# Reordered start-up schedule across all five engines: weight and x loads, first-group matmuls, rank-A and packing steps, gathers, and placement of the hi/lo splits

A Trainium2 kernel in raw Bass, reviewed for correctness before it was run.

## The reference

~~~python
import numpy as np
import jax
import jax.numpy as jnp
def _softmax(x, axis=-1):
    return jax.nn.softmax(x, axis=axis)
def _gelu(x):
    return jax.nn.gelu(x, approximate=True)
def _silu(x):
    return jax.nn.silu(x)
def _sigmoid(x):
    return jax.nn.sigmoid(x)
def _layernorm(x, axis=-1, eps=1e-05):
    m = jnp.mean(x, axis=axis, keepdims=True)
    v = jnp.var(x, axis=axis, keepdims=True)
    return (x - m) / jnp.sqrt(v + eps)
def _scatter_add(tgt, idx, src, axis=0):
    return tgt.at[idx].add(src)
def _segment_sum(src, seg, n):
    return jax.ops.segment_sum(src, seg, n)
kernel_name = 'mk_rec_standalone_d1_rec_r8_4a066f'
def setup_inputs(seed: int=0):
    np.random.seed(seed)
    _w = jnp.asarray
    def _rec_inputs():
        import jax
        import jax.numpy as jnp
        _rk = jax.random.key(seed)
        r_x = -0.000292821 + 1.00034 * jax.random.normal(jax.random.fold_in(_rk, 1), (2048, 1024), jnp.float32)
        r_user_indices = jax.random.randint(jax.random.fold_in(_rk, 2), (2048,), 1, 9999, jnp.int32)
        r_item_indices = jax.random.randint(jax.random.fold_in(_rk, 3), (2048,), 2, 9994, jnp.int32)
        return (r_x, r_user_indices, r_item_indices)
    r_x, r_user_indices, r_item_indices = _rec_inputs()
    def _L0_rec_setup():
        import jax, jax.numpy as jnp
        import numpy as np
        IN_F = 1024
        OUT_F = 1024
        R = 16
        NUM_USERS = 1250
        NUM_ITEMS = 1250
        BATCH = 512
        SCALING = 32.0 / 16.0
        key = jax.random.key(seed)
        ks = jax.random.split(key, 9)
        return {'x': jax.random.normal(ks[0], (BATCH, IN_F), dtype=jnp.float32), 'user_indices': jax.random.randint(ks[1], (BATCH,), 0, NUM_USERS, dtype=jnp.int32), 'item_indices': jax.random.randint(ks[2], (BATCH,), 0, NUM_ITEMS, dtype=jnp.int32), 'W_base': jax.random.normal(ks[3], (OUT_F, IN_F), dtype=jnp.float32) * 0.02, 'b_base': jax.random.normal(ks[4], (OUT_F,), dtype=jnp.float32) * 0.02, 'A': jax.random.normal(ks[5], (R, IN_F), dtype=jnp.float32) * 0.02, 'B_user': jax.random.normal(ks[6], (NUM_USERS, OUT_F, R), dtype=jnp.float32) * 0.02, 'B_item': jax.random.normal(ks[7], (NUM_ITEMS, OUT_F, R), dtype=jnp.float32) * 0.02, 'W_common': jax.random.normal(ks[8], (OUT_F, R), dtype=jnp.float32) * 0.02}
    _L0_rec_all = _L0_rec_setup()
    _L0_rec_in = {k: v for k, v in _L0_rec_all.items() if k in ('W_base', 'b_base', 'A', 'B_user', 'B_item', 'W_common')}
    del _L0_rec_all
    return {'r_x': r_x, 'r_user_indices': r_user_indices, 'r_item_indices': r_item_indices, 'L0_rec_W_base': _L0_rec_in['W_base'], 'L0_rec_b_base': _L0_rec_in['b_base'], 'L0_rec_A': _L0_rec_in['A'], 'L0_rec_B_user': _L0_rec_in['B_user'], 'L0_rec_B_item': _L0_rec_in['B_item'], 'L0_rec_W_common': _L0_rec_in['W_common']}
def reference(r_x, r_user_indices, r_item_indices, L0_rec_W_base, L0_rec_b_base, L0_rec_A, L0_rec_B_user, L0_rec_B_item, L0_rec_W_common):
    import jax
    import jax.numpy as jnp
    def _L0_rec_ref(x, user_indices, item_indices, W_base, b_base, A, B_user, B_item, W_common):
        import jax, jax.numpy as jnp
        import numpy as np
        IN_F = 1024
        OUT_F = 1024
        R = 16
        NUM_USERS = 1250
        NUM_ITEMS = 1250
        BATCH = 512
        SCALING = 32.0 / 16.0
        base = x @ W_base.T + b_base
        a = x @ A.T
        Bu = B_user[user_indices]
        Bi = B_item[item_indices]
        user_part = jnp.einsum('bor,br->bo', Bu, a)
        item_part = jnp.einsum('bor,br->bo', Bi, a)
        common_part = a @ W_common.T
        return base + SCALING * (user_part + item_part + common_part)
    y = _L0_rec_ref(r_x, r_user_indices, r_item_indices, L0_rec_W_base, L0_rec_b_base, L0_rec_A, L0_rec_B_user, L0_rec_B_item, L0_rec_W_common)
    return y
_drawn_inputs = setup_inputs
def setup_inputs(seed=0):
    import zlib
    import numpy as np
    out = dict(_drawn_inputs(seed))
    spreads = {}
    factors = {}
    for name, (base, spread) in spreads.items():
        noise = np.random.default_rng([zlib.crc32(name.encode()), seed]).standard_normal(out[name].shape)
        drawn = base * np.exp(spread * noise) if base else spread * noise
        out[name] = jnp.asarray(drawn.astype(out[name].dtype))
    for name, factor in factors.items():
        out[name] = (out[name] * factor).astype(out[name].dtype)
    return out
~~~

## The kernel before

This version passed the check below.

~~~python
from contextlib import ExitStack
import concourse.bass as bass
from concourse import mybir
P = 128
BATCH, IN_F, OUT_F, R = 2048, 1024, 1024, 16
ROWS = 1250
TABLES = 2
KC = IN_F // P
BANK = 512
HALVES = OUT_F // BANK
TILES = BATCH // P
GT = 3
GROUPS = -(-TILES // GT)
GS = GT * P
COLS = TILES * TABLES
GC = GT * TABLES
RB = 2
CHUNKS = R // RB
CHUNK = RB * OUT_F
SLOTS = 3
WSLOTS = 3
XH = KC // 2
ABSENT = float(1 << 16)
TABLE_CHUNKS = TABLES * ROWS * CHUNKS
INFO = 2 + 2 * R
LO = 64
NL = LO + TABLES * R
NC = LO + R + 1
CH = 2 * R + 1
def tiles_of(g):
    return range(g * GT, min((g + 1) * GT, TILES))
def samples_of(g):
    return len(tiles_of(g)) * P
def rec_kernel(nc, idx, x_t, w_t, a_t, bias, common_t, table, out):
    f32, f32r, i32 = mybir.dt.float32, mybir.dt.float32r, mybir.dt.int32
    ALU, ACT, AX = mybir.AluOpType, mybir.ActivationFunctionType, mybir.AxisListType
    table_chunks = table.rearrange("n (c k) -> (n c) k", c=CHUNKS)
    ctx = ExitStack()
    with ctx:
        def sb(name, shape, dt=f32):
            return ctx.enter_context(nc.sbuf_tensor(name, shape, dt))
        def pb(name, shape):
            return ctx.enter_context(nc.psum_tensor(name, shape, f32))
        def sem(name):
            return ctx.enter_context(nc.semaphore(name))
        w_hi = sb("w_hi", [P, KC, OUT_F], f32r)
        w_lo = sb("w_lo", [P, KC, OUT_F], f32r)
        x_raw = sb("x_raw", [P, 2, XH * GS])
        x_hi = sb("x_hi", [P, 2, KC, GS], f32r)
        x_lo = sb("x_lo", [P, 2, KC, GS], f32r)
        a_raw = sb("a_raw", [P, KC, R])
        a_hl = sb("a_hl", [P, KC, 2 * R], f32r)
        last_w = sb("last_w", [NL, OUT_F], f32r)
        common_w = sb("common_w", [NC, OUT_F], f32r)
        at_sb = sb("at_sb", [2 * R, GS])
        a_part = sb("a_part", [P, GT, R])
        a_all = sb("a_all", [P, TILES, R])
        a_split = sb("a_split", [P, GT, 2, R])
        low = sb("low", [P, GT, NL + NC])
        last_t = sb("last_t", [NL, 2, GS], f32r)
        common_a = sb("common_a", [NC, 2, GS], f32r)
        idx_i = sb("idx_i", [P, COLS], i32)
        row = sb("row", [P, COLS])
        wrap = sb("wrap", [P, COLS])
        in_mask = sb("in_mask", [P, GROUPS * GC])
        last_mask = sb("last_mask", [P, COLS])
        counts = sb("counts", [P, 2, GROUPS * GC])
        first = sb("first", [P, GROUPS, GC + 1])
        place = sb("place", [P, GROUPS * GC])
        info = sb("info", [P, TILES, TABLES, INFO], f32r)
        sample = sb("sample", [P, TILES])
        count_f = sb("count_f", [P, GS])
        ident = sb("ident", [P, P])
        onehot = sb("onehot", [P, GC, P], f32r)
        entry_row = sb("entry_row", [P, 2])
        entry_sample = sb("entry_sample", [P, GROUPS])
        entry_a = sb("entry_a", [P, 2 * R])
        a_entry = sb("a_entry", [P, R])
        first_chunk = sb("first_chunk", [P, 1])
        chunk_no = sb("chunk_no", [P, CHUNKS])
        fetch = sb("fetch", [P, 2, CHUNKS], i32)
        select = sb("select", [P, 2, GS], f32r)
        rows = sb("rows", [P, SLOTS, CHUNK])
        staging = sb("staging", [P, WSLOTS, OUT_F])
        out_sb = staging[:, 0:2, :]
        acc_sb = sb("acc", [P, OUT_F])
        acc = acc_sb[:, :]
        ones, below = acc_sb[:, 0:P], acc_sb[:, P:2 * P]
        last_raw = staging[0:NL, KC % WSLOTS, :]
        common_raw = staging[0:NC, (KC + 1) % WSLOTS, :]
        acc_hi = sb("acc_hi", [P, OUT_F], f32r)
        acc_lo = sb("acc_lo", [P, OUT_F], f32r)
        longest = sb("longest", [P, 1])
        longest_i = sb("longest_i", [P, 1], i32)
        over = sb("over", [P, COLS])
        over_chunk = sb("over_chunk", [P, COLS])
        over_fetch_all = x_raw[:, 0, 0:COLS * CHUNKS].bitcast(i32).rearrange("p (c k) -> p c k", k=CHUNKS)
        over_fetch = sb("over_fetch", [P, TABLES, CHUNKS], i32)
        over_a = sb("over_a", [P, TABLES, R])
        main_ps = [pb(f"main_ps{i}", [P, OUT_F]) for i in range(GT)]
        ps_a = pb("ps_a", [P, BANK])
        ps_b = pb("ps_b", [P, BANK])
        at_ps = ps_a[0:2 * R, 0:GS]
        common_ps = ps_a[0:NC, 0:GS]
        entry_row_ps = ps_a[:, GS:GS + 2]
        entry_a_ps = ps_a[:, GS:GS + 2 * R]
        a_ps = ps_b[:, 0:GT * 2 * R].rearrange("p (t r) -> p t r", r=2 * R)
        counts_ps = ps_b[:, 0:2 * COLS]
        last_ps = ps_b[0:NL, P:P + GS]
        idx_loaded, a_loaded = sem("idx_loaded"), sem("a_loaded")
        last_loaded, common_loaded = sem("last_loaded"), sem("common_loaded")
        x_loaded = [sem(f"x_loaded{i}") for i in range(2)]
        w_loaded = [sem(f"w_loaded{i}") for i in range(WSLOTS)]
        gathered = [sem(f"gathered{i}") for i in range(SLOTS)]
        stored = [sem(f"stored{i}") for i in range(2)]
        consts_ready, ones_made = sem("consts_ready"), sem("ones_made")
        rows_cleared, common_cleared = sem("rows_cleared"), sem("common_cleared")
        a_hi_done, x_hi_done, w_hi_done = sem("a_hi_done"), sem("x_hi_done"), sem("w_hi_done")
        at_copied, low_copied, shared_hi = sem("at_copied"), sem("low_copied"), sem("shared_hi")
        info_ready, common_spread = sem("info_ready"), sem("common_spread")
        acc_hi_done, evacuated = sem("acc_hi_done"), sem("evacuated")
        x_lo_done = [sem("x_lo_done_dve"), sem("x_lo_done_pool")]
        w_lo_done = [sem("w_lo_done_dve"), sem("w_lo_done_pool")]
        dve_step, a_lo_done = sem("dve_step"), sem("a_lo_done")
        in_mask_ready, counts_taken, onehot_ready = sem("in_mask_ready"), sem("counts_taken"), sem("onehot_ready")
        entry_row_taken, entry_a_taken = sem("entry_row_taken"), sem("entry_a_taken")
        fetch_ready, select_ready = sem("fetch_ready"), sem("select_ready")
        a_taken, a_split_ready, low_ready = sem("a_taken"), sem("a_split_ready"), sem("low_ready")
        rows_used, acc_lo_done, shared_ready = sem("rows_used"), sem("acc_lo_done"), sem("shared_ready")
        longest_ready = sem("longest_ready")
        counts_done, at_done, a_done = sem("counts_done"), sem("at_done"), sem("a_done")
        entry_row_done, entry_a_done, low_t_done = sem("entry_row_done"), sem("entry_a_done"), sem("low_t_done")
        x_used, tile_done = sem("x_used"), sem("tile_done")
        over_ready, over_used = sem("over_ready"), sem("over_used")
        over_gathered = [sem(f"over_gathered{i}") for i in range(2)]
        over_stored, over_cleared, over_turn = sem("over_stored"), sem("over_cleared"), sem("over_turn")
        CONSTS = 9
        def x_half(buf, g, half):
            return buf[:, g % 2, half * XH:(half + 1) * XH, 0:samples_of(g)]
        def x_raw_half(g, half):
            n = samples_of(g)
            return x_raw[:, half, 0:XH * n].rearrange("p (k b) -> p k b", b=n)
        def wait_x_lo(eng, g, half):
            eng.wait_ge(x_lo_done[half], g + 1)
        def wait_w_lo(eng, k):
            eng.wait_ge(w_lo_done[k % 2], k // 2 + 1)
        def make_x_lo(eng, g, half):
            eng.wait_ge(x_hi_done, 2 * g + half + 1)
            eng.tensor_tensor(x_half(x_lo, g, half), x_raw_half(g, half), x_half(x_hi, g, half).bitcast(f32),
                              ALU.subtract).then_inc(x_lo_done[half], 1)
        def make_w_lo(eng, k):
            eng.wait_ge(w_hi_done, k + 1)
            eng.tensor_tensor(w_lo[:, k, :], staging[:, k % WSLOTS, :], w_hi[:, k, :].bitcast(f32),
                              ALU.subtract).then_inc(w_lo_done[k % 2], 1)
        block = ctx.enter_context(nc.Block())
        @block.sync
        def _(sp):
            def load_x(g, half):
                if g >= 1:
                    wait_x_lo(sp, g - 1, half)
                n = samples_of(g)
                at = g * KC * GS + half * XH * n
                sp.dma_start(x_raw[:, half, 0:XH * n], x_t[:, at:at + XH * n]).then_inc(x_loaded[half], 16)
            def stage_free(n):
                if n >= WSLOTS:
                    wait_w_lo(sp, n - WSLOTS)
            def load_w(k):
                stage_free(k)
                sp.dma_start(staging[:, k % WSLOTS, :], w_t[:, k, :]).then_inc(w_loaded[k % WSLOTS], 16)
            sp.dma_start(idx_i[:, :], idx).then_inc(idx_loaded, 16)
            sp.dma_start(a_raw[:, :, :], a_t).then_inc(a_loaded, 16)
            load_x(0, 0)
            load_w(0)
            load_x(0, 1)
            for k in range(1, 6):
                load_w(k)
            load_x(1, 0)
            load_x(1, 1)
            for k in range(6, KC):
                load_w(k)
            stage_free(KC)
            for part in range(3):
                for tab in range(TABLES):
                    at = (part * TABLES + tab) * R
                    sp.dma_start(last_raw[at:at + R, :],
                                 table[(tab + 1) * ROWS - 1, :].rearrange("(r o) -> r o", r=R)).then_inc(last_loaded, 16)
            stage_free(KC + 1)
            for at in (0, R, LO):
                sp.dma_start(common_raw[at:at + R, :], common_t).then_inc(common_loaded, 16)
            for at in (2 * R, LO + R):
                sp.dma_start(common_raw[at:at + 1, :], bias).then_inc(common_loaded, 16)
            for t in range(TILES):
                if t % GT == 0 and t // GT + 2 < GROUPS:
                    load_x(t // GT + 2, 0)
                    load_x(t // GT + 2, 1)
                sp.wait_ge(evacuated, t + 1)
                sp.dma_start(out[t * P:(t + 1) * P, :], out_sb[:, t % 2, :]).then_inc(stored[t % 2], 16)
            for i in range(2):
                sp.wait_ge(stored[i], 16 * (TILES // 2))
        @block.gpsimd
        def _(pool):
            pool.memset(ones, 1.0).then_inc(ones_made, 1)
            pool.memset(in_mask[:, COLS:GROUPS * GC], 0.0).then_inc(consts_ready, 1)
            pool.memset(counts[:, :, :], 0.0).then_inc(consts_ready, 1)
            pool.memset(first[:, :, 0:1], 0.0).then_inc(consts_ready, 1)
            pool.iota(count_f[:, :], pattern=[[1, GS]], base=1, channel_multiplier=0,
                      allow_small_or_imprecise_dtypes=True).then_inc(consts_ready, 1)
            pool.iota(chunk_no[:, :], pattern=[[1, CHUNKS]], base=-CHUNKS, channel_multiplier=0,
                      allow_small_or_imprecise_dtypes=True).then_inc(consts_ready, 1)
            whole = TILES // GT * GT
            pool.iota(sample[:, 0:whole], pattern=[[0, whole // GT], [P, GT]], base=1, channel_multiplier=1,
                      allow_small_or_imprecise_dtypes=True).then_inc(consts_ready, 1)
            pool.iota(sample[:, whole:TILES], pattern=[[P, TILES - whole]], base=1, channel_multiplier=1,
                      allow_small_or_imprecise_dtypes=True).then_inc(consts_ready, 1)
            pool.wait_ge(ones_made, 1)
            pool.affine_select(out=below, in_=ones, compare_op=ALU.is_gt, fill=0.0, base=0,
                               pattern=[[1, P]], channel_multiplier=-1).then_inc(consts_ready, 1)
            pool.affine_select(out=ident[:, :], in_=ones, compare_op=ALU.is_equal, fill=0.0, base=0,
                               pattern=[[1, P]], channel_multiplier=-1).then_inc(consts_ready, 1)
            for s in range(SLOTS):
                pool.memset(rows[:, s, :], 0.0).then_inc(rows_cleared, 1)
            make_x_lo(pool, 0, 1)
            make_w_lo(pool, 1)
            pool.memset(common_w[:, :].bitcast(f32), 0.0).then_inc(common_cleared, 1)
            pool.memset(low[:, :, NL:NL + NC], 0.0).then_inc(common_cleared, 1)
            pool.wait_ge(common_cleared, 2)
            for bias_row in (2 * R, LO + R):
                pool.memset(low[:, :, NL + bias_row:NL + bias_row + 1], 1.0).then_inc(common_cleared, 1)
            pool.wait_ge(rows_cleared, SLOTS)
            def gather(g, chunks):
                pool.wait_ge(fetch_ready, g + 1)
                for c in chunks:
                    n = g * CHUNKS + c
                    if n >= SLOTS:
                        pool.wait_ge(rows_used, n - SLOTS + 1)
                    pool.indirect_dma_start(
                        out=rows[:, n % SLOTS, :], out_offset=None, in_=table_chunks,
                        in_offset=bass.IndirectOffsetOnAxis(ap=fetch[:, g % 2, c:c + 1], axis=0),
                        bounds_check=TABLE_CHUNKS - 1, oob_is_err=False).then_inc(gathered[n % SLOTS], 16)
            gather(0, range(SLOTS))
            make_w_lo(pool, 3)
            make_w_lo(pool, 5)
            make_x_lo(pool, 1, 1)
            gather(0, range(SLOTS, SLOTS + 1))
            make_w_lo(pool, 7)
            gather(0, range(SLOTS + 1, CHUNKS))
            gather(1, range(SLOTS))
            make_x_lo(pool, 2, 1)
            gather(1, range(SLOTS, CHUNKS))
            for g in range(2, GROUPS):
                gather(g, range(CHUNKS))
                if g + 1 < GROUPS:
                    make_x_lo(pool, g + 1, 1)
            pool.wait_ge(longest_ready, 1)
            for i in range(2):
                pool.wait_ge(stored[i], 16 * (TILES // 2))
            last_chunk = pool.to_reg(TABLE_CHUNKS - 1)
            with pool.If(pool.value_load(longest_i[0:1, 0:1], min_val=0, max_val=GC * P) > P):
                pool.sem_inc(over_turn, 1)
                with pool.Fori(0, TILES) as t:
                    pool.wait_ge(over_ready, t + 1)
                    pool.sem_inc(over_cleared, 1)
                    for n in range(TABLES * CHUNKS):
                        if n >= 2:
                            pool.wait_ge(over_used, t * (TABLES * CHUNKS) + n - 1)
                            pool.sem_inc(over_cleared, 1)
                        pool.indirect_dma_start(
                            out=rows[:, n % 2, :], out_offset=None, in_=table_chunks,
                            in_offset=bass.IndirectOffsetOnAxis(
                                ap=over_fetch[:, n // CHUNKS, n % CHUNKS:n % CHUNKS + 1], axis=0),
                            bounds_check=last_chunk, oob_is_err=False).then_inc(over_gathered[n % 2], 16)
                    pool.wait_ge(over_used, (t + 1) * (TABLES * CHUNKS))
                    pool.sem_inc(over_cleared, 1)
                    pool.dma_start(out[bass.ds(t * P, P), :], acc, accum_op=ALU.add).then_inc(over_stored, 16)
                    pool.wait_ge(over_stored, t * 16 + 16)
                    pool.sem_inc(over_turn, 1)
        @block.scalar
        def _(act):
            def make_x_hi(g, half):
                act.wait_ge(x_loaded[half], 16 * (g + 1))
                if g >= 2:
                    act.wait_ge(x_used, g - 1)
                act.activation(x_half(x_hi, g, half), x_raw_half(g, half), ACT.Copy).then_inc(x_hi_done, 1)
            def make_w_hi(k):
                act.wait_ge(w_loaded[k % WSLOTS], 16 * (k // WSLOTS + 1))
                act.activation(w_hi[:, k, :], staging[:, k % WSLOTS, :], ACT.Copy).then_inc(w_hi_done, 1)
            def copy_at(g):
                act.wait_ge(at_done, g + 1)
                if g >= 1:
                    act.wait_ge(a_done, g)
                n = samples_of(g)
                act.activation(at_sb[:, 0:n], at_ps[:, 0:n], ACT.Copy).then_inc(at_copied, 1)
            def spread_a(g):
                act.wait_ge(a_split_ready, 2 * (g + 1))
                ts, n = tiles_of(g), len(tiles_of(g))
                split = a_split[:, 0:n, :, :].rearrange("p t s r -> p t (s r)")
                act.activation(info[:, ts[0]:ts[-1] + 1, :, 2:INFO],
                               split.unsqueeze(2).broadcast_to([P, n, TABLES, 2 * R]), ACT.Copy).then_inc(info_ready, 1)
                if g == 0:
                    act.wait_ge(common_cleared, 4)
                else:
                    act.wait_ge(low_t_done, g)
                act.activation(low[:, 0:n, NL:NL + 2 * R], split, ACT.Copy).then_inc(common_spread, 1)
                act.activation(low[:, 0:n, NL + LO:NL + LO + R], a_split[:, 0:n, 0, :], ACT.Copy).then_inc(common_spread, 1)
            def copy_low(g):
                act.wait_ge(low_t_done, g + 1)
                if g >= 2:
                    act.wait_ge(tile_done, GT * (g - 1))
                n = samples_of(g)
                act.activation(last_t[:, g % 2, 0:n], last_ps[:, 0:n], ACT.Copy).then_inc(low_copied, 1)
                act.activation(common_a[:, g % 2, 0:n], common_ps[:, 0:n], ACT.Copy).then_inc(low_copied, 1)
            def make_acc_hi(g):
                act.wait_ge(rows_used, CHUNKS * (g + 1))
                if g >= 1:
                    act.wait_ge(tile_done, GT * g)
                act.activation(acc_hi[:, :], acc, ACT.Copy).then_inc(acc_hi_done, 1)
            def evacuate(t):
                act.wait_ge(tile_done, t + 1)
                if t >= 2:
                    act.wait_ge(stored[t % 2], 16 * (t // 2))
                act.activation(out_sb[:, t % 2, :], main_ps[t % GT][:, :], ACT.Copy).then_inc(evacuated, 1)
            act.wait_ge(a_loaded, 16)
            act.activation(a_hl[:, :, 0:R], a_raw[:, :, :], ACT.Copy, scale=2.0).then_inc(a_hi_done, 1)
            make_x_hi(0, 0)
            make_w_hi(0)
            make_x_hi(0, 1)
            make_w_hi(1)
            make_w_hi(2)
            copy_at(0)
            make_w_hi(3)
            spread_a(0)
            make_w_hi(4)
            make_w_hi(5)
            make_x_hi(1, 0)
            make_x_hi(1, 1)
            copy_low(0)
            make_w_hi(6)
            make_w_hi(7)
            act.wait_ge(last_loaded, 16 * 3 * TABLES)
            act.activation(last_w[:, :], last_raw, ACT.Copy).then_inc(shared_hi, 1)
            act.wait_ge(common_loaded, 16 * 5)
            act.activation(common_w[0:CH, :], common_raw[0:CH, :], ACT.Copy).then_inc(shared_hi, 1)
            act.activation(common_w[LO:NC, :], common_raw[LO:NC, :], ACT.Copy).then_inc(shared_hi, 1)
            copy_at(1)
            make_acc_hi(0)
            evacuate(0)
            spread_a(1)
            evacuate(1)
            evacuate(2)
            copy_low(1)
            make_x_hi(2, 0)
            make_x_hi(2, 1)
            copy_at(2)
            make_acc_hi(1)
            evacuate(3)
            evacuate(4)
            spread_a(2)
            copy_low(2)
            for g in range(2, GROUPS):
                t, more = g * GT, g + 1 < GROUPS
                if more:
                    make_x_hi(g + 1, 0)
                    make_x_hi(g + 1, 1)
                    copy_at(g + 1)
                evacuate(t - 1)
                make_acc_hi(g)
                if more:
                    spread_a(g + 1)
                evacuate(t)
                if more:
                    copy_low(g + 1)
                    evacuate(t + 1)
        @block.vector
        def _(dve):
            steps = [0]
            def link(ins):
                steps[0] += 1
                ins.then_inc(dve_step, 1)
                dve.wait_ge(dve_step, steps[0])
            def take_a(g):
                ts, n = tiles_of(g), len(tiles_of(g))
                t0, t1 = ts[0], ts[-1] + 1
                dve.wait_ge(a_done, g + 1)
                link(dve.tensor_copy(a_part[:, 0:n, :], a_ps[:, 0:n, 0:R]))
                dve.tensor_tensor(a_all[:, t0:t1, :], a_part[:, 0:n, :], a_ps[:, 0:n, R:2 * R],
                                  ALU.add).then_inc(a_taken, 1)
                dve.wait_ge(a_taken, g + 1)
                if g >= 1:
                    dve.wait_ge(common_spread, 2 * g)
                dve.tensor_copy(a_split[:, 0:n, 0, :].bitcast(f32r), a_all[:, t0:t1, :]).then_inc(a_split_ready, 1)
                dve.wait_ge(a_split_ready, 2 * g + 1)
                dve.tensor_tensor(a_split[:, 0:n, 1, :].bitcast(f32r), a_all[:, t0:t1, :], a_split[:, 0:n, 0, :],
                                  ALU.subtract).then_inc(a_split_ready, 1)
                dve.wait_ge(a_split_ready, 2 * (g + 1))
                if g >= 1:
                    dve.wait_ge(low_t_done, g)
                both = [P, n, TABLES, R]
                mask = last_mask[:, t0 * TABLES:t1 * TABLES].rearrange("p (t u) -> p t u", u=TABLES)
                mask = mask.unsqueeze(3).broadcast_to(both)
                for part, which in enumerate((0, 1, 0)):
                    masked = low[:, 0:n, part * TABLES * R:(part + 1) * TABLES * R]
                    dve.tensor_tensor(masked.rearrange("p t (u r) -> p t u r", u=TABLES),
                                      a_split[:, 0:n, which, :].unsqueeze(2).broadcast_to(both), mask,
                                      ALU.mult).then_inc(low_ready, 1)
            def make_onehot(g):
                if g >= 1:
                    dve.wait_ge(entry_a_done, g)
                n = len(tiles_of(g)) * TABLES
                dve.tensor_tensor(onehot[:, 0:n, :], count_f[:, 0:P].unsqueeze(1).broadcast_to([P, n, P]),
                                  place[:, g * GC:g * GC + n].unsqueeze(2).broadcast_to([P, n, P]),
                                  ALU.is_equal).then_inc(onehot_ready, 1)
            def take_rows(g):
                dve.wait_ge(entry_row_done, g + 1)
                dve.tensor_copy(entry_row[:, :], entry_row_ps).then_inc(entry_row_taken, 1)
                dve.wait_ge(entry_row_taken, g + 1)
                link(dve.tensor_copy(entry_sample[:, g:g + 1], entry_row[:, 0:1]))
                link(dve.tensor_scalar(first_chunk[:, :], entry_row[:, 1:2], 0.0, ABSENT, ALU.is_equal, ALU.mult))
                link(dve.tensor_scalar(first_chunk[:, :], first_chunk[:, :], entry_row[:, 1:2], float(CHUNKS),
                                       ALU.add, ALU.mult))
                dve.tensor_scalar(fetch[:, g % 2, :], chunk_no[:, :], first_chunk[:, 0:1], None,
                                  ALU.add).then_inc(fetch_ready, 1)
            def take_entries(g):
                dve.wait_ge(entry_a_done, g + 1)
                dve.tensor_copy(entry_a[:, :], entry_a_ps).then_inc(entry_a_taken, 1)
                dve.wait_ge(entry_a_taken, g + 1)
                link(dve.tensor_tensor(a_entry[:, :], entry_a[:, 0:R], entry_a[:, R:2 * R], ALU.add))
                if g >= 2:
                    dve.wait_ge(tile_done, GT * (g - 1))
                n = samples_of(g)
                dve.tensor_scalar(select[:, g % 2, 0:n], count_f[:, 0:n], entry_sample[:, g:g + 1], None,
                                  ALU.is_equal).then_inc(select_ready, 1)
            def multiply_rows(rows_r, a_r, start):
                if start:
                    return dve.tensor_scalar(acc, rows_r, a_r, None, ALU.mult)
                return dve.scalar_tensor_tensor(acc, rows_r, a_r, acc, ALU.mult, ALU.add)
            def row_products(g, chunks):
                for c in chunks:
                    n = g * CHUNKS + c
                    dve.wait_ge(gathered[n % SLOTS], 16 * (n // SLOTS + 1))
                    for j in range(RB):
                        r = c * RB + j
                        ins = multiply_rows(rows[:, n % SLOTS, j * OUT_F:(j + 1) * OUT_F], a_entry[:, r:r + 1], r == 0)
                        if j < RB - 1:
                            link(ins)
                    ins.then_inc(rows_used, 1)
                    dve.wait_ge(rows_used, n + 1)
            def make_acc_lo(g):
                if g >= 1:
                    dve.wait_ge(tile_done, GT * g)
                dve.wait_ge(acc_hi_done, g + 1)
                dve.tensor_tensor(acc_lo[:, :], acc, acc_hi[:, :].bitcast(f32), ALU.subtract).then_inc(acc_lo_done, 1)
                dve.wait_ge(acc_lo_done, g + 1)
            dve.wait_ge(a_hi_done, 1)
            dve.scalar_tensor_tensor(a_hl[:, :, R:2 * R], a_raw[:, :, :], 2.0, a_hl[:, :, 0:R].bitcast(f32),
                                     ALU.mult, ALU.subtract).then_inc(a_lo_done, 1)
            dve.wait_ge(idx_loaded, 16)
            link(dve.tensor_copy(row[:, :], idx_i[:, :]))
            link(dve.tensor_scalar(wrap[:, :], row[:, :], 0.0, float(ROWS), ALU.is_lt, ALU.mult))
            link(dve.tensor_tensor(row[:, :], row[:, :], wrap[:, :], ALU.add))
            link(dve.tensor_scalar(row[:, :], row[:, :], 0.0, float(ROWS - 1), ALU.max, ALU.min))
            dve.wait_ge(consts_ready, CONSTS)
            dve.tensor_scalar(in_mask[:, 0:COLS], row[:, :], float(ROWS - 1), None, ALU.is_lt).then_inc(in_mask_ready, 1)
            make_x_lo(dve, 0, 0)
            make_w_lo(dve, 0)
            link(dve.tensor_scalar(last_mask[:, :], row[:, :], float(ROWS - 1), None, ALU.is_ge))
            row_v = row[:, :].rearrange("p (t u) -> p t u", u=TABLES)
            for tab in range(TABLES):
                link(dve.tensor_scalar(row_v[:, :, tab], row_v[:, :, tab], float(tab * ROWS + 1), None, ALU.add))
            link(dve.tensor_copy(info[:, :, :, 1], row_v))
            link(dve.tensor_copy(info[:, :, :, 0], sample[:, :].unsqueeze(2).broadcast_to([P, TILES, TABLES])))
            dve.wait_ge(counts_done, 1)
            dve.tensor_copy(counts[:, :, 0:COLS], counts_ps.rearrange("p (s c) -> p s c", s=2)).then_inc(counts_taken, 1)
            dve.wait_ge(counts_taken, 1)
            total = counts[:, 1, :].rearrange("p (g j) -> p g j", j=GC)
            for j in range(GC):
                link(dve.tensor_tensor(first[:, :, j + 1], first[:, :, j], total[:, :, j], ALU.add))
            place_v = place[:, :].rearrange("p (g j) -> p g j", j=GC)
            link(dve.tensor_tensor(place_v, counts[:, 0, :].rearrange("p (g j) -> p g j", j=GC),
                                   first[:, :, 0:GC], ALU.add))
            dve.wait_ge(in_mask_ready, 1)
            link(dve.scalar_tensor_tensor(place[:, :], place[:, :], 1.0, in_mask[:, :], ALU.add, ALU.mult))
            make_onehot(0)
            make_w_lo(dve, 2)
            take_rows(0)
            take_a(0)
            make_w_lo(dve, 4)
            take_entries(0)
            make_onehot(1)
            row_products(0, range(0, 2))
            make_w_lo(dve, 6)
            make_x_lo(dve, 1, 0)
            row_products(0, range(2, 5))
            take_rows(1)
            row_products(0, range(5, CHUNKS))
            dve.wait_ge(shared_hi, 3)
            dve.tensor_tensor(last_w[LO:NL, :], last_raw[LO:NL, :], last_w[LO:NL, :].bitcast(f32),
                              ALU.subtract).then_inc(shared_ready, 1)
            dve.tensor_tensor(common_w[LO:NC, :], common_raw[LO:NC, :], common_w[LO:NC, :].bitcast(f32),
                              ALU.subtract).then_inc(shared_ready, 1)
            make_acc_lo(0)
            take_a(1)
            take_entries(1)
            make_onehot(2)
            row_products(1, range(0, 4))
            take_rows(2)
            make_x_lo(dve, 2, 0)
            row_products(1, range(4, CHUNKS))
            make_acc_lo(1)
            take_a(2)
            take_entries(2)
            for g in range(2, GROUPS):
                more = g + 1 < GROUPS
                if more:
                    make_onehot(g + 1)
                row_products(g, range(0, 4))
                if more:
                    take_rows(g + 1)
                row_products(g, range(4, CHUNKS))
                if more:
                    make_x_lo(dve, g + 1, 0)
                    take_a(g + 1)
                make_acc_lo(g)
                if more:
                    take_entries(g + 1)
            link(dve.tensor_reduce(longest[:, :], first[:, :, GC], axis=AX.X, op=ALU.max))
            dve.tensor_copy(longest_i[:, :], longest[:, :]).then_inc(longest_ready, 1)
            dve.wait_ge(longest_ready, 1)
            with dve.If(dve.value_load(longest_i[0:1, 0:1], min_val=0, max_val=GC * P) > P):
                link(dve.tensor_scalar(over[:, :], place[:, 0:COLS], float(P), None, ALU.is_gt))
                link(dve.tensor_scalar(over_chunk[:, :], over[:, :], -ABSENT, ABSENT, ALU.mult, ALU.add))
                link(dve.tensor_tensor(over_chunk[:, :], over_chunk[:, :], row[:, :], ALU.add))
                link(dve.tensor_scalar(over_chunk[:, :], over_chunk[:, :], float(CHUNKS), None, ALU.mult))
                link(dve.tensor_tensor(over_fetch_all[:, :, :],
                                       over_chunk[:, :].unsqueeze(2).broadcast_to([P, COLS, CHUNKS]),
                                       chunk_no[:, :].unsqueeze(1).broadcast_to([P, COLS, CHUNKS]), ALU.add))
                with dve.Fori(0, TILES) as t:
                    before = steps[0]
                    per_turn = TABLES + TABLES * (R - CHUNKS)
                    def turn_link(ins, n):
                        ins.then_inc(dve_step, 1)
                        dve.wait_ge(dve_step, t * per_turn + (before + n))
                    dve.wait_ge(over_turn, t + 1)
                    for tab in range(TABLES):
                        turn_link(dve.tensor_scalar(over_a[:, tab, :], a_all[:, bass.ds(t, 1), :].squeeze(1),
                                                    over[:, bass.ds(t * TABLES + tab, 1)], None, ALU.mult), tab + 1)
                    dve.tensor_copy(over_fetch[:, :, :],
                                    over_fetch_all[:, bass.ds(t * TABLES, TABLES), :]).then_inc(over_ready, 1)
                    links = TABLES
                    for n in range(TABLES * CHUNKS):
                        tab, c = divmod(n, CHUNKS)
                        dve.wait_ge(over_gathered[n % 2], t * (16 * TABLES * CHUNKS // 2) + 16 * (n // 2 + 1))
                        for j in range(RB):
                            r = c * RB + j
                            ins = multiply_rows(rows[:, n % 2, j * OUT_F:(j + 1) * OUT_F], over_a[:, tab, r:r + 1],
                                                n == 0 and j == 0)
                            if j < RB - 1:
                                links += 1
                                turn_link(ins, links)
                        ins.then_inc(over_used, 1)
                        dve.wait_ge(over_used, t * (TABLES * CHUNKS) + n + 1)
        @block.tensor
        def _(pe):
            def rank_a(g):
                wait_x_lo(pe, g, 0)
                wait_x_lo(pe, g, 1)
                pe.wait_ge(entry_row_taken, g + 1)
                if g >= 1:
                    pe.wait_ge(low_copied, 2 * g)
                n = samples_of(g)
                for k in range(KC):
                    pe.matmul(at_ps[:, 0:n], a_hl[:, k, :], x_hi[:, g % 2, k, 0:n], start=(k == 0), stop=False)
                    last = pe.matmul(at_ps[0:R, 0:n], a_hl[:, k, 0:R], x_lo[:, g % 2, k, 0:n], start=False,
                                     stop=(k == KC - 1))
                last.then_inc(at_done, 1)
            def transpose_a(g):
                pe.wait_ge(at_copied, g + 1)
                if g == 0:
                    pe.wait_ge(counts_taken, 1)
                else:
                    pe.wait_ge(low_copied, 2 * g)
                for j in range(len(tiles_of(g))):
                    last = pe.transpose(a_ps[:, j, :], at_sb[:, j * P:(j + 1) * P], ident[0:2 * R, 0:2 * R])
                last.then_inc(a_done, 1)
            def pack_rows(g):
                pe.wait_ge(onehot_ready, g + 1)
                if g >= 1:
                    pe.wait_ge(low_copied, 2 * g)
                cols = [(t, tab) for t in tiles_of(g) for tab in range(TABLES)]
                for c, (t, tab) in enumerate(cols):
                    last = pe.matmul(entry_row_ps, onehot[:, c, :], info[:, t, tab, 0:2], start=(c == 0),
                                     stop=(c == len(cols) - 1))
                last.then_inc(entry_row_done, 1)
            def pack_a(g):
                pe.wait_ge(info_ready, g + 1)
                pe.wait_ge(at_copied, g + 1)
                cols = [(t, tab) for t in tiles_of(g) for tab in range(TABLES)]
                for c, (t, tab) in enumerate(cols):
                    last = pe.matmul(entry_a_ps, onehot[:, c, :], info[:, t, tab, 2:INFO], start=(c == 0),
                                     stop=(c == len(cols) - 1))
                last.then_inc(entry_a_done, 1)
            def transpose_low(g):
                pe.wait_ge(low_ready, 3 * (g + 1))
                pe.wait_ge(common_spread, 2 * (g + 1))
                pe.wait_ge(entry_a_taken, g + 1)
                for j in range(len(tiles_of(g))):
                    to = slice(j * P, (j + 1) * P)
                    pe.transpose(last_ps[:, to], low[:, j, 0:NL], ident[:, :])
                    last = pe.transpose(common_ps[:, to], low[:, j, NL:NL + NC], ident[:, :])
                last.then_inc(low_t_done, 1)
            def base_step(t, half, k):
                g, j = divmod(t, GT)
                to = main_ps[t % GT][:, half * BANK:(half + 1) * BANK]
                b, o = slice(j * P, (j + 1) * P), slice(half * BANK, (half + 1) * BANK)
                pe.matmul(to, x_hi[:, g % 2, k, b], w_hi[:, k, o], start=(k == 0), stop=False)
                pe.matmul(to, x_hi[:, g % 2, k, b], w_lo[:, k, o], start=False, stop=False)
                return pe.matmul(to, x_lo[:, g % 2, k, b], w_hi[:, k, o], start=False, stop=False)
            def base(t, half):
                g = t // GT
                wait_x_lo(pe, g, 0)
                wait_x_lo(pe, g, 1)
                pe.wait_ge(evacuated, t - GT + 1)
                for k in range(KC):
                    last = base_step(t, half, k)
                if half == HALVES - 1 and t == tiles_of(g)[-1]:
                    last.then_inc(x_used, 1)
            def finish(t):
                g, j = divmod(t, GT)
                b = slice(j * P, (j + 1) * P)
                pe.wait_ge(shared_ready, 2)
                pe.wait_ge(low_copied, 2 * (g + 1))
                for half in range(HALVES):
                    o = slice(half * BANK, (half + 1) * BANK)
                    pe.matmul(main_ps[t % GT][:, o], last_t[:, g % 2, b], last_w[:, o], start=False, stop=False)
                    pe.matmul(main_ps[t % GT][:, o], common_a[:, g % 2, b], common_w[:, o], start=False, stop=False)
                pe.wait_ge(select_ready, g + 1)
                pe.wait_ge(acc_lo_done, g + 1)
                for half in range(HALVES):
                    o = slice(half * BANK, (half + 1) * BANK)
                    pe.matmul(main_ps[t % GT][:, o], select[:, g % 2, b], acc_hi[:, o], start=False, stop=False)
                    last = pe.matmul(main_ps[t % GT][:, o], select[:, g % 2, b], acc_lo[:, o], start=False, stop=True)
                last.then_inc(tile_done, 1)
            pe.wait_ge(consts_ready, CONSTS)
            pe.wait_ge(ones_made, 1)
            pe.wait_ge(in_mask_ready, 1)
            pe.matmul(counts_ps[:, 0:COLS], below, in_mask[:, 0:COLS], start=True, stop=True)
            pe.matmul(counts_ps[:, COLS:2 * COLS], ones, in_mask[:, 0:COLS], start=True,
                      stop=True).then_inc(counts_done, 1)
            for k in range(KC):
                wait_x_lo(pe, 0, k // XH)
                wait_w_lo(pe, k)
                for t in tiles_of(0):
                    for half in range(HALVES):
                        last = base_step(t, half, k)
                if k == KC - 1:
                    last.then_inc(x_used, 1)
                if k == 0:
                    pack_rows(0)
                elif k == 1:
                    pe.wait_ge(a_lo_done, 1)
                    rank_a(0)
                elif k == 2:
                    transpose_a(0)
                elif k == 3:
                    pack_a(0)
                elif k == 4:
                    transpose_low(0)
                elif k == 5:
                    pack_rows(1)
                elif k == 6:
                    rank_a(1)
            finish(0)
            transpose_a(1)
            base(3, 0)
            finish(1)
            pack_a(1)
            base(3, 1)
            finish(2)
            transpose_low(1)
            base(4, 0)
            pack_rows(2)
            base(4, 1)
            rank_a(2)
            base(5, 0)
            transpose_a(2)
            base(5, 1)
            finish(3)
            finish(4)
            pack_a(2)
            transpose_low(2)
            pack_rows(3)
            for g in range(2, GROUPS):
                t, more = g * GT, g + 1 < GROUPS
                base(t, 0)
                base(t, 1)
                if more:
                    rank_a(g + 1)
                finish(t - 1)
                if more:
                    transpose_a(g + 1)
                    base(t + 1, 0)
                    pack_a(g + 1)
                    base(t + 1, 1)
                finish(t)
                if more:
                    transpose_low(g + 1)
                    base(t + 2, 0)
                    if g + 2 < GROUPS:
                        pack_rows(g + 2)
                    base(t + 2, 1)
                    finish(t + 1)
def kernel(**inputs):
    import numpy as np
    import concourse.bacc as bacc
    from concourse.bass_utils import run_bass_kernel_spmd
    a = {k: np.asarray(v) for k, v in inputs.items()}
    idx = np.stack([a["r_user_indices"].reshape(TILES, P), a["r_item_indices"].reshape(TILES, P)], axis=-1)
    x = a["r_x"].reshape(BATCH, KC, P).transpose(2, 1, 0)
    x_t = np.concatenate([x[:, :, g * GS:g * GS + samples_of(g)].reshape(P, -1) for g in range(GROUPS)], axis=1)
    tables = np.concatenate([a["L0_rec_B_user"], a["L0_rec_B_item"]], axis=0).transpose(0, 2, 1)
    arrays = {
        "idx": idx.transpose(1, 0, 2).reshape(P, COLS),
        "x_t": x_t,
        "w_t": a["L0_rec_W_base"].reshape(OUT_F, KC, P).transpose(2, 1, 0),
        "a_t": a["L0_rec_A"].reshape(R, KC, P).transpose(2, 1, 0),
        "bias": a["L0_rec_b_base"].reshape(1, OUT_F),
        "common_t": a["L0_rec_W_common"].T,
        "table": tables.reshape(TABLES * ROWS, R * OUT_F),
    }
    arrays = {k: np.ascontiguousarray(v) for k, v in arrays.items()}
    nc = bacc.Bacc("TRN2", target_bir_lowering=False, num_devices=1)
    args = [nc.dram_tensor(k, v.shape, mybir.dt.from_np(v.dtype), kind="ExternalInput").ap() for k, v in arrays.items()]
    args.append(nc.dram_tensor("out", (BATCH, OUT_F), mybir.dt.float32, kind="ExternalOutput").ap())
    rec_kernel(nc, *args)
    return run_bass_kernel_spmd(nc, [arrays], core_ids=[0]).results[0]["out"]
~~~

## The change

The change reorders work so that the first group's low-rank path starts earlier. All eight weight chunks are streamed before group 1's x, and the PE interleaves rank, transpose and packing steps of group 0 between the first weight chunks through a small `first_group` helper. The hi/lo splits of later x groups move to points on ScalarE, VectorE and GpSimd where their operands should already be present. Arithmetic, buffers and semaphores stay the same; only program order per engine changes.

~~~diff
--- before.py
+++ after.py
@@ -171,14 +171,12 @@
             sp.dma_start(a_raw[:, :, :], a_t).then_inc(a_loaded, 16)
             load_x(0, 0)
             load_w(0)
             load_x(0, 1)
-            for k in range(1, 6):
+            for k in range(1, KC):
                 load_w(k)
             load_x(1, 0)
             load_x(1, 1)
-            for k in range(6, KC):
-                load_w(k)
             stage_free(KC)
             for part in range(3):
                 for tab in range(TABLES):
                     at = (part * TABLES + tab) * R
@@ -239,12 +237,13 @@
                         bounds_check=TABLE_CHUNKS - 1, oob_is_err=False).then_inc(gathered[n % SLOTS], 16)
             gather(0, range(SLOTS))
             make_w_lo(pool, 3)
             make_w_lo(pool, 5)
-            make_x_lo(pool, 1, 1)
             gather(0, range(SLOTS, SLOTS + 1))
             make_w_lo(pool, 7)
-            gather(0, range(SLOTS + 1, CHUNKS))
+            gather(0, range(SLOTS + 1, SLOTS + 2))
+            make_x_lo(pool, 1, 1)
+            gather(0, range(SLOTS + 2, CHUNKS))
             gather(1, range(SLOTS))
             make_x_lo(pool, 2, 1)
             gather(1, range(SLOTS, CHUNKS))
             for g in range(2, GROUPS):
@@ -329,14 +328,14 @@
             copy_at(0)
             make_w_hi(3)
             spread_a(0)
             make_w_hi(4)
+            copy_low(0)
             make_w_hi(5)
+            make_w_hi(6)
+            make_w_hi(7)
             make_x_hi(1, 0)
             make_x_hi(1, 1)
-            copy_low(0)
-            make_w_hi(6)
-            make_w_hi(7)
             act.wait_ge(last_loaded, 16 * 3 * TABLES)
             act.activation(last_w[:, :], last_raw, ACT.Copy).then_inc(shared_hi, 1)
             act.wait_ge(common_loaded, 16 * 5)
             act.activation(common_w[0:CH, :], common_raw[0:CH, :], ACT.Copy).then_inc(shared_hi, 1)
@@ -344,13 +343,13 @@
             copy_at(1)
             make_acc_hi(0)
             evacuate(0)
             spread_a(1)
+            make_x_hi(2, 0)
+            make_x_hi(2, 1)
             evacuate(1)
             evacuate(2)
             copy_low(1)
-            make_x_hi(2, 0)
-            make_x_hi(2, 1)
             copy_at(2)
             make_acc_hi(1)
             evacuate(3)
             evacuate(4)
@@ -487,12 +486,12 @@
             take_entries(0)
             make_onehot(1)
             row_products(0, range(0, 2))
             make_w_lo(dve, 6)
+            row_products(0, range(2, 4))
+            take_rows(1)
             make_x_lo(dve, 1, 0)
-            row_products(0, range(2, 5))
-            take_rows(1)
-            row_products(0, range(5, CHUNKS))
+            row_products(0, range(4, CHUNKS))
             dve.wait_ge(shared_hi, 3)
             dve.tensor_tensor(last_w[LO:NL, :], last_raw[LO:NL, :], last_w[LO:NL, :].bitcast(f32),
                               ALU.subtract).then_inc(shared_ready, 1)
             dve.tensor_tensor(common_w[LO:NC, :], common_raw[LO:NC, :], common_w[LO:NC, :].bitcast(f32),
@@ -501,10 +500,10 @@
             take_a(1)
             take_entries(1)
             make_onehot(2)
             row_products(1, range(0, 4))
+            make_x_lo(dve, 2, 0)
             take_rows(2)
-            make_x_lo(dve, 2, 0)
             row_products(1, range(4, CHUNKS))
             make_acc_lo(1)
             take_a(2)
             take_entries(2)
@@ -514,11 +513,13 @@
                     make_onehot(g + 1)
                 row_products(g, range(0, 4))
                 if more:
                     take_rows(g + 1)
-                row_products(g, range(4, CHUNKS))
+                row_products(g, range(4, CHUNKS - 1))
                 if more:
                     make_x_lo(dve, g + 1, 0)
+                row_products(g, range(CHUNKS - 1, CHUNKS))
+                if more:
                     take_a(g + 1)
                 make_acc_lo(g)
                 if more:
                     take_entries(g + 1)
@@ -644,31 +645,32 @@
             pe.wait_ge(in_mask_ready, 1)
             pe.matmul(counts_ps[:, 0:COLS], below, in_mask[:, 0:COLS], start=True, stop=True)
             pe.matmul(counts_ps[:, COLS:2 * COLS], ones, in_mask[:, 0:COLS], start=True,
                       stop=True).then_inc(counts_done, 1)
-            for k in range(KC):
+            def first_group(k, tiles):
                 wait_x_lo(pe, 0, k // XH)
                 wait_w_lo(pe, k)
-                for t in tiles_of(0):
+                for t in tiles:
                     for half in range(HALVES):
                         last = base_step(t, half, k)
-                if k == KC - 1:
-                    last.then_inc(x_used, 1)
-                if k == 0:
-                    pack_rows(0)
-                elif k == 1:
-                    pe.wait_ge(a_lo_done, 1)
-                    rank_a(0)
-                elif k == 2:
-                    transpose_a(0)
-                elif k == 3:
-                    pack_a(0)
-                elif k == 4:
-                    transpose_low(0)
-                elif k == 5:
-                    pack_rows(1)
-                elif k == 6:
-                    rank_a(1)
+                return last
+            first_group(0, range(0, 3))
+            pack_rows(0)
+            pe.wait_ge(a_lo_done, 1)
+            rank_a(0)
+            first_group(1, range(0, 1))
+            transpose_a(0)
+            first_group(1, range(1, 3))
+            pack_a(0)
+            first_group(2, range(0, 3))
+            transpose_low(0)
+            first_group(3, range(0, 3))
+            first_group(4, range(0, 3))
+            pack_rows(1)
+            first_group(5, range(0, 3))
+            first_group(6, range(0, 3))
+            rank_a(1)
+            first_group(7, range(0, 3)).then_inc(x_used, 1)
             finish(0)
             transpose_a(1)
             base(3, 0)
             finish(1)
~~~

## The check

The check is the build for the chip, then a run in the instruction-level simulator with its race detector on. The run must end, and the outputs must be finite and agree with the reference within bounds. The ways it can end:

A. it passes
B. a data race: two accesses to the same memory (SBUF, PSUM or DRAM) that nothing orders, a PSUM bank conflict among them
C. a semaphore race: a wait that different increments can meet, or an increment or clear that is not ordered with a wait and can change what the wait sees
D. deadlock or hang: instructions wait on each other for ever, whether the build finds the cycle, the simulator stops, or the run times out
E. NaN or inf turns up in an output or on the way
F. wrong values: finite, but they differ from the reference by more than the check allows
G. a read of memory that was never written or still holds another tile's data, or an access out of bounds
H. the build refuses the kernel: no space, an operand or instruction that the hardware rules do not allow, or a check of the builder such as low-precision accumulation
I. the chip stops the program with an error

## The review, before the run

No wait value or buffer changes, so the risks are a cyclic wait and an ordering that used to follow from program order.

**Deadlock at start-up.**
- PE now runs `pack_rows(0)` and `rank_a(0)` before chunk 1. `rank_a(0)` needs `entry_row_taken` 1, which VectorE gives after `make_w_lo(dve, 2)`. That needs `w_hi_done` 3, and ScalarE reaches `make_w_hi(2)` before its first PE wait, `copy_at(0)`. `x_lo_done[1]` comes from GpSimd's first split. Closed.
- `transpose_a(0)` follows `first_group(1, range(0, 1))`, which needs `w_lo_done[1]` 1. GpSimd makes it before any gather. Closed.
- `copy_low(0)` now precedes `make_w_hi(5)`. It needs `transpose_low(0)`, which needs chunk 2, `pack_a(0)` and `take_entries(0)`. `take_entries(0)` follows `make_w_lo(dve, 4)`, which needs `w_hi_done` 5, and `make_w_hi(4)` comes before `copy_low(0)`. Nothing here needs chunk 5 or later.
- SP: `load_w(6)` waits for w_lo 3 and `load_w(7)` for w_lo 4. Neither depends on group 1's x, so moving `load_x(1, ·)` behind them closes no loop.
- GpSimd: `make_x_lo(pool, 1, 1)` sits after gather 4, which needs `rows_used` 2. VectorE has that before `make_w_lo(dve, 6)`. The split needs `x_hi_done` 4, which follows `make_w_hi(7)`. VectorE's chunks 2 and 3 need gathers 2 and 3, both issued earlier.
- `take_rows(1)` needs `pack_rows(1)`, after chunks 3 and 4, with `onehot_ready` 2 and `low_copied` 2. All are available. `rank_a(1)` before chunk 7 needs both halves of x_lo(1) and `entry_row_taken` 2, and neither needs chunk 7 on PE.

**Deadlock later.**
- ScalarE's `make_x_hi(2, ·)` now precedes `evacuate(1)`. It needs `x_used` 1, from chunk 7, and `x_loaded` 48. SP issues `load_x(2, ·)` at t=0, before its first `evacuated` wait.
- In the loop, `make_x_lo(dve, g + 1, 0)` precedes row chunk 7. Its x_hi needs `x_used` g and a load gated on x_lo(g), not on that row chunk. GpSimd's gather 7 needs `rows_used` 8g+5, reached after row chunk 4.
- For g=5, `more` is false and row chunks 4 to 6 plus 7 still cover the range.

**PSUM.**
- Bank `ps_a` keeps its order: pack_rows, rank_a, pack_a, transpose_low. Each step waits for the previous reader through `entry_row_taken`, `at_copied`, `entry_a_taken` or `low_copied`.
- In `ps_b`, counts, a_ps and last_ps are separated by `counts_taken`, `low_ready` and `low_copied`.
- Each accumulation group in these shared banks is contiguous on PE, so no `start=True` clears an open group. The Trainium skill's PSUM page describes that hazard. The open `main_ps` groups use other banks.

**SBUF reuse.**
- x_hi/x_lo buffer 0 is rewritten for group 2 only after `x_used` 1. That increment is on the last matmul of `first_group(7, range(0, 3)).then_inc(x_used, 1)`, behind all of group 0's readers.
- x_raw: `load_x(g, half)` still waits for x_lo(g-1, half).
- staging: slot 2 (`last_raw`) waits for w_lo 5 and slot 0 (`common_raw`) for w_lo 6. `out_sb` is overwritten only after `tile_done`, which follows `shared_ready` 2 and w_lo 7.
- `fetch[:, 0]` is rewritten by `take_rows(2)` after VectorE has waited for all of group 0's gathers.
- `acc` is updated only after `link` or the `rows_used` wait, also across the new split at row chunk 7. `first_chunk`, `onehot`, `low` and `at_sb` keep their guards.

**Semaphore counts.** x_hi_done still rises in the order (0,0), (0,1), (1,0), (1,1), (2,0). w_hi_done rises 0 to 7. Odd w_lo comes only from GpSimd and even only from VectorE. `dve_step` is numbered as the code is emitted.

**Numerics and build.** The order of k within each bank is unchanged, as are shapes and operands. `k // XH` still selects the right x half.

Least trusted: `copy_low(0)` ahead of `make_w_hi(5)` to `make_w_hi(7)`, since GpSimd's w_lo 5 and later gathers now hang on the PE's low transpose. The chain above has no back edge.

Chances: A 0.93, B 0.025, C 0.01, D 0.02, E 0.002, F 0.005, G 0.004, H 0.003, I 0.001.

Forecast: A

## The result

The version passed the check.

## Which parts matter

Each of these was run through the same check:

- the change without its part at lines 175 to 175 (from `for k in range(1, 6):`) of the kernel before: deadlocked ("DeadlockException: Deadlock detected! / simulate(): machine quiescent with 51 timeline(s) still parked — deadlock: /   core 0 I-1625: parked on DeviceAcquire { device: Engine { engine: PE, component: WAIT_STAGE }, role: OTHER, parts: DeviceParts { mask: 65535, mode: 0 } }")
- the change without its part at lines 179 to 246 (from `for k in range(6, KC):`) of the kernel before: failed with a data race ("RaceCondition: Single-core race (core 0) / WRITE(staging) without proper synchronization with prior op WRITE(staging) that updates w_loaded0 to 48, but this WRITE only waited on w_loaded0 >= 32. Both are SDMA packets (numbered per (queue, engine) ring, over the whole run, in the order their producers registered them): prior is packets on HWDGE queue of SP (qSPDynamicHW) engines 0,1,2,3,4,5,6,7,8,9,10,11,12,13,14,15 (#10 on engine 0); current is packets on HWDGE queue of SP (qSPDynamicHW) engines 0,1,2,3,4,5,6,7,8,9,10,11,12,13,14,15 (#14 on engine 0): sa")
- the change without its part at lines 518 to 670 (from `row_products(g, range(4, CHUNKS))`) of the kernel before: passed the check

## Why

The change moves work within each engine's program and alters no wait value, apart from the `dve_step` numbers, which follow the order of emission. Among other things, it needs that no moved wait closes a cycle with its producer, that reuse of each buffer is still ordered, and that every chunk is loaded and split once.

**Weight loads.** `for k in range(1, KC):` now issues chunks 1 to 7, after `load_w(0)`, and the later `for k in range(6, KC):` is gone. Slot 0 of `staging` takes chunks 0, 3 and 6, so `w_loaded[0]` ends at 48. The runs decide that these two edits belong together.

- Without the first, chunks 6 and 7 are never loaded. ScalarE reaches `make_w_hi(6)` after `make_w_hi(5)` and waits for 48, but slot 0 only ever gives 32. VectorE's `make_w_lo(dve, 6)` waits behind that, and so does SP's `stage_free(KC + 1)`. The run deadlocked. The message as printed names one instruction, parked on PE's WAIT_STAGE; this chain comes from the code.
- Without the part that deletes the second loop, chunks 6 and 7 are each loaded twice. The second `load_w(6)` waits only for w_lo 3, which stands on `w_loaded[0]` at 32. The report says the same: "updates w_loaded0 to 48, but this WRITE only waited on w_loaded0 >= 32". That part also holds the GpSimd reordering, so the run says nothing about the old GpSimd order alone.

**`copy_low(0)` on ScalarE.** It now stands after `make_w_hi(4)` and before `make_w_hi(5)`. It waits for `low_t_done` 1 from `transpose_low(0)`. On PE that step comes after chunk 2, so PE's own order puts no chunk above 2 ahead of it. It also needs `entry_a_taken` 1 from `take_entries(0)`, which on VectorE follows `make_w_lo(dve, 4)`. That split waits for `w_hi_done` 5, already given by `make_w_hi(4)`.

One place earlier would close a cycle. ScalarE's `copy_low(0)`, then ahead of `make_w_hi(4)`, would wait for PE, PE for `take_entries(0)`, and VectorE, standing before that at `make_w_lo(dve, 4)`, for `make_w_hi(4)`. That slip was not run.

**PE start-up order.** With the part at lines 518 to 670 left out, the old PE loop runs `transpose_low(0)` after chunk 4, still ahead of chunk 5. That run passed. The new PE order, and the new place of `make_x_lo(dve, g + 1, 0)` in the later loop, are therefore not needed to pass the check. Placing `transpose_low(0)` behind chunk 5 would block, since `make_w_hi(5)` stands behind `copy_low(0)`; not run.

**Group 1's x.** ScalarE splits it after `make_w_hi(7)`. That needs `load_w(7)`, which waits for w_lo 4 and for nothing of group 1. GpSimd's `make_x_lo(pool, 1, 1)` follows `gather(0, range(SLOTS + 1, SLOTS + 2))`. That gather fetches row chunk 4 and needs `rows_used` 2, which VectorE gives in `row_products(0, range(0, 2))`, before `make_w_lo(dve, 6)`. `rank_a(1)` follows chunk 6 on PE, and its x splits need no later PE step.

**Reuse of x buffer 0.** Group 2's `make_x_hi` waits for `x_used` 1. That increment sits on the last matmul of `first_group(7, range(0, 3)).then_inc(x_used, 1)`, and PE issues all of its own other readers of group 0's x earlier.

**Values.** `first_group` keeps chunks in order 0 to 7 for every tile, so each accumulation starts at k = 0. Chunk 1 is split over `range(0, 1)` and `range(1, 3)`, which covers tiles 0 to 2 once.

The evidence does not settle the ScalarE, GpSimd or early VectorE moves one by one. No time was shown.

## On a chip

The simulator pass leaves open whether the new order is faster on a chip: the Trainium skill's SBUF page says VectorE instructions in two-port modes block GpSimd's descriptor writing, which could delay the gathers moved here. Nothing shown was run on a chip.

## The review in hindsight

The forecast was right. The deciding step was following `copy_low(0)` back through `transpose_low(0)` and `take_entries(0)` to `make_w_lo(dve, 4)` and finding that "Nothing here needs chunk 5 or later". That wait would close a cycle one place earlier, and the review named it as the place to trust least.

There is one real gap. The review's semaphore counts cover `x_hi_done`, `w_hi_done`, the w_lo semaphores and `dve_step`, but not `w_loaded`. The two edits to the SP loops are where the runs with a part left out failed, once by missing loads and once by repeated ones. Counting slot 0 as chunks 0, 3 and 6 and slot 1 as chunks 1, 4 and 7, each giving 48 against the waits in `make_w_hi(6)` and `make_w_hi(7)`, would have covered this in one line. For the weight loads the review states what `load_w(6)` and `load_w(7)` wait for, but not that each chunk is issued exactly once.

## What to carry to other kernels

When a change merges or splits a loop of loads, count the issues per slot against the largest wait: missing loads hung here, and repeated loads raced with the earlier write to the same slot. When a wait moves earlier on one engine, follow its producer back through the other engines' program order and check that the chain reaches no instruction that now stands behind the wait. A reordering on one engine may be legal with either order on another, so judge each edge by what it needs.
